# A change to a kernel

A Trainium2 kernel in raw Bass. Each change is traced through the code before it is run; then its result is given, and at the end why.

## The inputs

The reference program's inputs, by name, type and shape:

~~~text
L0_attn_hidden_states: float32 [2, 1024, 512]
L0_attn_Wq: float32 [384, 512]
L0_attn_Wk: float32 [384, 512]
L0_attn_Wv: float32 [384, 512]
L0_attn_Wo: float32 [512, 384]
L0_attn_Wb: float32 [6, 512]
L0_attn_Wa: float32 [6, 512]
L0_attn_Wg: float32 [384, 512]
L0_attn_conv_q: float32 [384, 4]
L0_attn_conv_k: float32 [384, 4]
L0_attn_conv_v: float32 [384, 4]
L0_attn_o_norm_w: float32 [64]
L0_attn_A_log: float32 [6]
L0_attn_dt_bias: float32 [6]
L0_ffn_gate_W_packed: int32 [4096, 256]
L0_ffn_gate_scales: float32 [4096, 16]
L0_ffn_up_W_packed: int32 [4096, 256]
L0_ffn_up_scales: float32 [4096, 16]
L0_ffn_down_W_packed: int32 [512, 2048]
L0_ffn_down_scales: float32 [512, 128]
L1_attn_wq_d: float32 [512, 64]
L1_attn_wkv_d: float32 [512, 64]
L1_attn_wq_u: float32 [64, 256]
L1_attn_wk_u: float32 [64, 256]
L1_attn_wv_u: float32 [64, 512]
L1_attn_wo: float32 [512, 512]
L1_ffn_w_gate: float32 [512, 2048]
L1_ffn_w_up: float32 [512, 2048]
L1_ffn_w_down: float32 [2048, 512]
~~~

## The kernel

This version passes the check below. Parts that the changes do not touch are left out, as marked.

~~~python
from contextlib import ExitStack
import numpy as np
import concourse.bass as bass
from concourse import mybir
F32 = mybir.dt.float32
F32R = mybir.dt.float32r
F16 = mybir.dt.float16
BF16 = mybir.dt.bfloat16
I32 = mybir.dt.int32
ALU = mybir.AluOpType
ACT = mybir.ActivationFunctionType
AX = mybir.AxisListType
P = 128
BATCH, SEQ, DIM = 2, 1024, 512
TOKENS = BATCH * SEQ
TILES = TOKENS // P
KT = DIM // P
TB = 512
# ... lines 19 to 21 left out
class Scope:
    def __init__(self, nc, prefix):
        self.nc, self.prefix, self.stack, self.sems = nc, prefix, ExitStack(), []
# ... lines 25 to 32 left out
    def sb(self, name, shape, dt=F32):
        return self.stack.enter_context(self.nc.sbuf_tensor(f"{self.prefix}_{name}", shape, dt))
    def ps(self, name, shape, dt=F32):
        return self.stack.enter_context(self.nc.psum_tensor(f"{self.prefix}_{name}", shape, dt))
    def sem(self, name):
        self.sems.append(self.nc.alloc_semaphore(name=f"{self.prefix}_{name}"))
        return self.sems[-1]
    def block(self):
        return self.stack.enter_context(self.nc.Block())
def matmul3(pe, out, w_hi, w_lo, x_hi, x_lo, start, stop):
    pe.matmul(out, w_hi, x_hi, start=start, stop=False)
    pe.matmul(out, w_hi, x_lo, start=False, stop=False)
    return pe.matmul(out, w_lo, x_hi, start=False, stop=stop)
# ... lines 46 to 55 left out
        normed = s.sb("normed", [P, 2, DIM])
        turned = [s.ps(f"turned{b}", [P, KT, P]) for b in range(2)]
        stats_done, moments, rstd_done = s.sem("stats_done"), s.sem("moments"), s.sem("rstd_done")
        const_ready = s.sem("const_ready")
        normed_done, turned_done = s.sem("normed_done"), s.sem("turned_done")
        hi_done, lo_done = s.sem("hi_done"), s.sem("lo_done")
        block = s.block()
        @block.gpsimd
        def _(pool):
            pool.memset(power[:], -0.5).then_inc(const_ready, 1)
            pool.wait_ge(const_ready, 1)
            pool.wait_ge(moments, 7)
            pool.tensor_tensor(rstd[:], var[:], power[:], ALU.pow).then_inc(rstd_done, 1)
# ... lines 69 to 90 left out
            def low(i, b):
                dve.wait_ge(hi_done, i + 1)
                cols = bass.ts(i, P)
                dve.tensor_tensor(feat_lo[:, :, cols], turned[b][:], feat_hi[:, :, cols].bitcast(F32),
                                  ALU.subtract).then_inc(lo_done, 1)
# ... lines 96 to 101 left out
        def _(pe):
            pe.sem_inc(turned_done, 2)
            with pe.Fori(0, TILES // 2) as i:
                for b in range(2):
                    pe.wait_ge(normed_done, 2 * i + b + 1)
                    pe.wait_ge(lo_done, 2 * i + b + 1)
                    for kt in range(KT):
                        last = pe.transpose(turned[b][:, kt, :], normed[:, b, feature_tiles(kt)], ident[:])
                    last.then_inc(turned_done, 1)
        @block.scalar
        def _(act):
            with act.Fori(0, TILES // 2) as i:
                for b in range(2):
                    act.wait_ge(turned_done, 2 * i + b + 3)
                    act.copy(feat_hi[:, :, bass.ts(2 * i + b, P)], turned[b][:]).then_inc(hi_done, 1)
# ... lines 117 to 124 left out
        scale = s.sb("scale", [P, FP4_COLS])
# ... lines 126 to 136 left out
        loaded = s.sem("loaded")
# ... lines 138 to 143 left out
        block = s.block()
# ... lines 145 to 286 left out
            def body(it, last):
                for t in range(STEPS):
                    n = STEPS * it + t
                    if not (last and t == STEPS - 1):
                        nxt = t + 1
                        gate_up(n + 1, 2 * it + nxt // BLOCKS, (nxt // BLOCKS) % 2, nxt % BLOCKS)
                    down(n, t // BLOCKS, t)
# ... lines 294 to 298 left out
KEY = HEADS0 * HEAD_DIM0
CT = KEY // P
CHUNK = P
CHUNKS = SEQ // CHUNK
BH = BATCH * HEADS0
# ... lines 304 to 310 left out
    return np.ascontiguousarray(np.stack([np.asarray(m, np.float32) for m in out], 1))
# ... lines 312 to 322 left out
        arrived = s.sem("arrived")
# ... lines 324 to 327 left out
        block = s.block()
        @block.sync
        def _(sp):
            sp.dma_start(taps[:], conv_w.rearrange("p i t -> p (i t)")).then_inc(arrived, 16)
            for tile in range(CT):
                for q in range(3):
                    if tile:
                        sp.wait_ge(w_lo_done, 3 * (tile - 1) + q + 1)
                    sp.dma_start(w32[q][:], w_qkv[tile, q]).then_inc(arrived_w[q], 16)
        @block.gpsimd
        def _(pool):
            pool.memset(padded[:, :, 0:CONV - 1], 0.0).then_inc(zeroed, 1)
# ... lines 340 to 414 left out
        rows = s.sb("rows", [P, KEY + 2 * HEADS0])
# ... lines 416 to 420 left out
        arrived = s.sem("arrived")
# ... lines 422 to 425 left out
        block = s.block()
        @block.sync
        def _(sp):
            sp.dma_start(w32[:], w_gate.rearrange("k p n -> p k n")).then_inc(arrived, 16)
            sp.dma_start(rows[:], head_rows.partition_broadcast(P)).then_inc(arrived, 16)
        @block.gpsimd
        def _(pool):
            with pool.Fori(0, TILES // 2) as i:
                for b in range(2):
                    pool.wait_ge(product_done, 2 * i + b + 1)
                    cols = bass.ts(2 * i + b, P)
                    pool.tensor_copy(tile_hi[:, b], feat_hi[:, :, cols]).then_inc(tiled, 1)
                    pool.tensor_copy(tile_lo[:, b], feat_lo[:, :, cols]).then_inc(tiled, 1)
# ... lines 439 to 499 left out
def delta_rule(nc, stream, ident, mask, hidden, qkv, beta, decay, w_out):
    with Scope(nc, "dr") as s:
# ... lines 502 to 519 left out
        att = s.sb("att", [P, BH, P])
# ... lines 521 to 528 left out
        arrived, residual_in = s.sem("arrived"), s.sem("residual_in")
# ... lines 530 to 532 left out
        turned, sums_done, dlog_done, fm_turned, kk_done, qk_done, t0_turned = (
            s.sem(x) for x in ("turned", "sums_done", "dlog_done", "fm_turned", "kk_done", "qk_done", "t0_turned"))
        y_ps, z_ps, w_ps, u_ps, o_ps, state_ps, o_turned, out_ps = (
            s.sem(x) for x in ("y_ps", "z_ps", "w_ps", "u_ps", "o_ps", "state_ps", "o_turned", "out_ps"))
# ... lines 537 to 539 left out
        summed, normed, scaled, small, a_done, att_done, tt_done, y_done, t_done = (
            s.sem(x) for x in ("summed", "normed", "scaled", "small", "a_done", "att_done", "tt_done", "y_done", "t_done"))
# ... lines 542 to 544 left out
        block = s.block()
# ... lines 546 to 566 left out
        def _(sp):
            sp.dma_start(w32, w_out.rearrange("(k p) n -> p k n", p=P)).then_inc(arrived, 16)
            with sp.Fori(0, CHUNKS) as c:
                for b in range(BATCH):
                    sp.wait_ge(gated, 2 * c + b + 1)
                    rows = hidden[bass.ds((b * CHUNKS + c) * P, P), :]
                    sp.dma_start(stream[:, tile_of(b, c), :], rows).then_inc(residual_in, 16)
# ... lines 574 to 639 left out
        def _(dve):
# ... lines 641 to 644 left out
            with dve.Fori(0, CHUNKS) as c:
# ... lines 646 to 724 left out
                for b in range(BATCH):
                    dve.wait_ge(out_ps, 2 * c + b + 1)
                    row = stream[:, tile_of(b, c), :]
                    bank = banks[(7, 0)[b]][:].rearrange("p (o n) -> p o n", o=1)
                    dve.tensor_tensor(row, row, bank, ALU.add).then_inc(written, 1)
        @block.tensor
        def _(pe):
            pe.wait_ge(w_lo_done, 1)
            pe.wait_ge(const_done, 2)
            with pe.Fori(0, CHUNKS) as c:
# ... lines 735 to 761 left out
                for kind, done in ((0, kk_done), (1, qk_done)):
                    pe.wait_ge(fm_done, 6 * c + 6)
                    for i in (0, 1, 2, 3, 4, 5, 6, 7, 8, 10, 9, 11):
                        b, h = divmod(i, HEADS0)
                        bank, col = (i % 2, i // 2) if i < 8 else (2, i - 8)
# ... lines 767 to 780 left out
                for level in range(LEVELS):
# ... lines 782 to 793 left out
                    for f in range(FOURS):
                        pe.wait_ge(y_done, FOURS * (LEVELS * c + level) + f + 1)
                        for j in range(4):
                            i = 4 * f + j
                            cols = slice(j * P, (j + 1) * P)
# ... lines 799 to 839 left out
                for b in range(BATCH):
# ... lines 841 to 844 left out
                    last.then_inc(out_ps, 1)
# ... lines 846 to 855 left out
HEADS1, HALF, HEAD_DIM1, LATENT = 16, 16, 32, 64
QUAD = 4
QUADS = HEADS1 // QUAD
QTILES = SEQ // P
STACK = 4 * HALF
def latents(nc, feat_hi, feat_lo, w_down, w_value, lat_hi, lat_lo, values):
    with Scope(nc, "lat") as s:
        wd32 = s.sb("wd32", [P, KT, P])
        wv32 = s.sb("wv32", [P, DIM])
        wd_hi, wd_lo = s.sb("wd_hi", [P, KT, P], F32R), s.sb("wd_lo", [P, KT, P], F32R)
        wv_hi, wv_lo = s.sb("wv_hi", [P, DIM], F32R), s.sb("wv_lo", [P, DIM], F32R)
        lat_ps = [s.ps(f"lat{b}", [P, TB]) for b in range(2)]
        val_ps = [s.ps(f"val{b}", [P, DIM]) for b in range(2)]
        arrived = s.sem("arrived")
        w_hi_done, w_lo_done = s.sem("w_hi_done"), s.sem("w_lo_done")
        lat_done, val_done = s.sem("lat_done"), s.sem("val_done")
        hi_done, lo_done = s.sem("hi_done"), s.sem("lo_done")
# ... lines 873 to 878 stand in the diff
            sp.dma_start(wv32[KV, :], w_value).then_inc(arrived, 16)
        @block.scalar
        def _(act):
            act.wait_ge(arrived, 32)
            act.copy(wd_hi[:], wd32[:]).then_inc(w_hi_done, 1)
            act.copy(wv_hi[KV, :], wv32[KV, :]).then_inc(w_hi_done, 1)
            for b in range(BLOCKS):
                act.wait_ge(lat_done, b + 1)
# ... lines 887 to 893 stand in the diff
            dve.wait_ge(w_hi_done, 2)
            dve.tensor_tensor(wd_lo[:], wd32[:], wd_hi[:].bitcast(F32), ALU.subtract).then_inc(w_lo_done, 1)
            dve.tensor_tensor(wv_lo[KV, :], wv32[KV, :], wv_hi[KV, :].bitcast(F32),
                              ALU.subtract).then_inc(w_lo_done, 1)
            for b in range(BLOCKS):
                dve.wait_ge(hi_done, b + 1)
                cols = slice(b * TB, (b + 1) * TB)
                dve.tensor_tensor(lat_lo[:, cols], lat_ps[b % 2][:], lat_hi[:, cols].bitcast(F32),
# ... lines 902 to 909 stand in the diff
            pe.wait_ge(w_lo_done, 2)
            for b in range(BLOCKS):
                if b >= 2:
                    pe.wait_ge(lo_done, b - 1)
                cols = slice(b * TB, (b + 1) * TB)
                for kt in range(KT):
                    last = matmul3(pe, lat_ps[b % 2][:], wd_hi[:, kt, :], wd_lo[:, kt, :],
                                   feat_hi[:, kt, cols], feat_lo[:, kt, cols], kt == 0, kt == KT - 1)
                last.then_inc(lat_done, 1)
            for i in range(TILES):
                if i % SUB == 0:
                    pe.wait_ge(lo_done, i // SUB + 1)
                if i >= 2:
                    pe.wait_ge(val_lo_done, i - 1)
# ... lines 924 to 1143 stand in the diff
        w32 = s.sb("w32", [P, kts, DIM])
        w_hi, w_lo = s.sb("w_hi", [P, kts, DIM], F32R), s.sb("w_lo", [P, kts, DIM], F32R)
        source = s.sb("source", [P, 2, width])
        x_hi, x_lo = s.sb("x_hi", [P, 2, kts, P], F32R), s.sb("x_lo", [P, 2, kts, P], F32R)
        turned = [s.ps(f"turned{b}", [P, kts, P]) for b in range(2)]
        out_ps = [s.ps(f"out{b}", [P, DIM]) for b in range(2)]
        arrived, w_hi_done, w_lo_done = s.sem("arrived"), s.sem("w_hi_done"), s.sem("w_lo_done")
        source_done, turned_done = s.sem("source_done"), s.sem("turned_done")
        hi_done, lo_done, out_done, added = (s.sem(x) for x in ("hi_done", "lo_done", "out_done", "added"))
        block = s.block()
        @block.sync
        def _(sp):
# ... lines 1156 to 1165 stand in the diff
            act.copy(w_hi[:], w32[:]).then_inc(w_hi_done, 1)
            with act.Fori(0, TILES // 2) as i:
                for b in range(2):
                    act.wait_ge(turned_done, 2 * i + b + 3)
                    act.wait_ge(out_done, 2 * i + b + 1)
                    act.copy(x_hi[:, b], turned[b][:]).then_inc(hi_done, 1)
        @block.vector
        def _(dve):
            dve.wait_ge(w_hi_done, 1)
            dve.tensor_tensor(w_lo[:], w32[:], w_hi[:].bitcast(F32), ALU.subtract).then_inc(w_lo_done, 1)
            dve.sem_inc(lo_done, 2)
            dve.sem_inc(added, 2)
            with dve.Fori(0, TILES // 2) as i:
                for b in range(2):
                    dve.wait_ge(hi_done, 2 * i + b + 1)
                    dve.tensor_tensor(x_lo[:, b], turned[b][:], x_hi[:, b].bitcast(F32),
                                      ALU.subtract).then_inc(lo_done, 1)
                for b in range(2):
                    dve.wait_ge(out_done, 2 * i + b + 3)
                    tile = stream[:, bass.ds(2 * i + b, 1), :]
                    dve.tensor_tensor(tile, tile, out_ps[b][:], ALU.add).then_inc(added, 1)
        @block.tensor
        def _(pe):
            pe.sem_inc(turned_done, 2)
            pe.sem_inc(out_done, 2)
            pe.wait_ge(w_lo_done, 1)
            with pe.Fori(0, TILES // 2) as i:
                for b in range(2):
                    pe.wait_ge(source_done, 2 * i + b + 1)
                    pe.wait_ge(lo_done, 2 * i + b + 1)
                    for k in range(kts):
                        last = pe.transpose(turned[b][:, k, :], source[:, b, k * P:(k + 1) * P], ident[:])
                    last.then_inc(turned_done, 1)
                for b in range(2):
                    pe.wait_ge(lo_done, 2 * i + b + 3)
                    pe.wait_ge(added, 2 * i + b + 1)
                    for k in range(kts):
                        last = matmul3(pe, out_ps[b][:], x_hi[:, b, k, :], x_lo[:, b, k, :],
# ... lines 1204 to 1220 stand in the diff
def sparse_feed_forward(nc, stream, feat_hi, feat_lo, weights):
    with Scope(nc, "sp") as s:
        WIDE = 4 * DIM
        staged = [s.sb(f"staged{b}", [P, WIDE]) for b in range(2)]
        w_hi = [s.sb(f"w_hi{q}", [P, WIDE], F32R) for q in range(3)]
        w_lo = [s.sb(f"w_lo{q}", [P, WIDE], F32R) for q in range(3)]
        silu = s.sb("silu", [P, 2, TB])
        hidden = s.sb("hidden", [P, 4, TB])
        size = s.sb("size", [P, 4, TB])
        beats = s.sb("beats", [P, 6, TB], BF16)
        wins = s.sb("wins", [P, 4, TB], BF16)
        h_hi = s.sb("h_hi", [P, 4, TB], F32R)
        h_lo = s.sb("h_lo", [P, 4, TB], F32R)
        gate_ps = [s.ps(f"gate{b}", [P, TB]) for b in range(2)]
        up_ps = [s.ps(f"up{b}", [P, TB]) for b in range(2)]
        down_ps = [s.ps(f"down{b}", [P, DIM]) for b in range(SUB)]
        arrived = [s.sem(f"arrived{q}") for q in range(3)]
# ... lines 1238 to 1243 left out
        block = s.block()
        @block.sync
        def _(sp):
            def load(group, part, slot):
                sp.dma_start(staged[slot][:], weights[bass.ds(group, 1), part, :, :]
                             .rearrange("g p c -> (g p) c")).then_inc(arrived[part], 16)
# ... lines 1250 to 1261 left out
        def _(dve):
# ... lines 1263 to 1269 left out
            def add(n, tb):
# ... lines 1271 to 1274 left out
            def body(g, first, last):
# ... lines 1276 to 1318 left out
        def _(act):
# ... lines 1320 to 1323 left out
            def body(g, last):
# ... lines 1325 to 1351 left out
        def _(pe):
            pe.sem_inc(down_done, SUB)
            def gate_up(n, g, tb):
                pe.wait_ge(w_hi_done, 3 * g + 2)
                pe.wait_ge(w_lo_done, 3 * g + 2)
                cols = slice(tb * TB, (tb + 1) * TB)
# ... lines 1358 to 1380 left out
            def body(g, last):
                for tb in range(BLOCKS):
                    n = BLOCKS * g + tb
                    nxt = tb + 1
                    if not (last and nxt == BLOCKS):
                        gate_up(n + 1, g + nxt // BLOCKS, nxt % BLOCKS)
                    down(n, g, tb)
# ... lines 1388 to 1394 left out
        stream = s.sb("stream", [P, TILES, DIM])
        ident = s.sb("ident", [P, P])
        arrived, stored = s.sem("arrived"), s.sem("stored")
# ... lines 1398 to 1401 left out
                def _(sp):
                    sp.dma_start(stream[:], hidden.rearrange("(i p) d -> p i d", p=P)).then_inc(arrived, 16)
                    sp.dma_start(ident[:], ident_in).then_inc(arrived, 16)
                    sp.dma_start(mask[:], masks_in).then_inc(arrived, 16)
                    sp.wait_ge(arrived, 48)
# ... lines 1407 to 1418 left out
            def _(sp):
                sp.dma_start(out.rearrange("(i p) d -> p i d", p=P), stream[:]).then_inc(stored, 16)
                sp.wait_ge(stored, 16)
def rotary_tables():
    inverse = (1.0 / 10000.0 ** (np.arange(0, HALF, 2, dtype=np.float32) / HALF)).astype(np.float32)
# ... lines 1424 to 1453 left out
        at = slice(side * LATENT, (side + 1) * LATENT)
        for which, cols in enumerate((w, w[..., swapped])):
# ... lines 1456 to 1486 left out
~~~

## The check

Each version is built for the chip and then run in the instruction-level simulator with its race detector on. The run must end, and the outputs must be finite and agree with the reference within bounds. A version can fail by a data race, a semaphore race, a deadlock, NaN or inf, wrong values, a read of memory that it has not written, or a refusal by the build. The simulator fills memory that was never written with NaN and refuses most reads of bytes that still belong to an earlier tile.

## Change 1, to the kernel above

~~~diff
--- before.py
+++ after.py
@@ -873,6 +873,9 @@
         val_hi_done, val_lo_done = s.sem("val_hi_done"), s.sem("val_lo_done")
         block = s.block()
         KV = slice(LATENT, 2 * LATENT)
+        def values_of(i, half):
+            b, tile = divmod(i, QTILES)
+            return values[:, QUADS * b:QUADS * (b + 1), tile, :, half * HEAD_DIM1:(half + 1) * HEAD_DIM1]
         @block.sync
         def _(sp):
             sp.dma_start(wd32[:], w_down.rearrange("(k p) n -> p k n", p=P)).then_inc(arrived, 16)
@@ -887,7 +890,7 @@
                 act.copy(lat_hi[:, b * TB:(b + 1) * TB], lat_ps[b % 2][:]).then_inc(hi_done, 1)
             for i in range(TILES):
                 act.wait_ge(val_done, i + 1)
-                act.copy(values[:, i, :, 0, :], val_ps[i % 2][:].rearrange("p (h d) -> p h d", h=HEADS1))\
+                act.copy(values_of(i, 0), val_ps[i % 2][:].rearrange("p (q h d) -> p q h d", q=QUADS, h=QUAD))\
                    .then_inc(val_hi_done, 1)
         @block.vector
         def _(dve):
@@ -902,8 +905,8 @@
                                   ALU.subtract).then_inc(lo_done, 1)
             for i in range(TILES):
                 dve.wait_ge(val_hi_done, i + 1)
-                dve.tensor_tensor(values[:, i, :, 1, :], val_ps[i % 2][:].rearrange("p (h d) -> p h d", h=HEADS1),
-                                  values[:, i, :, 0, :].bitcast(F32), ALU.subtract).then_inc(val_lo_done, 1)
+                dve.tensor_tensor(values_of(i, 1), val_ps[i % 2][:].rearrange("p (q h d) -> p q h d", q=QUADS, h=QUAD),
+                                  values_of(i, 0).bitcast(F32), ALU.subtract).then_inc(val_lo_done, 1)
         @block.tensor
         def _(pe):
             pe.wait_ge(w_hi_done, 2)
@@ -924,220 +927,324 @@
                 cols = slice(i * P, (i + 1) * P)
                 matmul3(pe, val_ps[i % 2][:], lat_hi[KV, cols], lat_lo[KV, cols], wv_hi[KV, :], wv_lo[KV, :],
                         True, True).then_inc(val_done, 1)
-def softmax_heads(nc, ident, lat_hi, lat_lo, values, w_up, cos_sin, mixed):
-    with Scope(nc, "att") as s:
-        wu32 = s.sb("wu32", [P, 2 * P])
-        wu_hi, wu_lo = s.sb("wu_hi", [P, 2 * P], F32R), s.sb("wu_lo", [P, 2 * P], F32R)
+def rotated_heads(nc, lat_hi, lat_lo, w_up, cos_sin, rotated):
+    with Scope(nc, "rot") as s:
+        wu32 = s.sb("wu32", [P, QUADS, 2 * P])
+        wu_hi, wu_lo = s.sb("wu_hi", [P, QUADS, 2 * P], F32R), s.sb("wu_lo", [P, QUADS, 2 * P], F32R)
         tables = s.sb("tables", [P, 2, SEQ])
-        rot_hi, rot_lo = s.sb("rot_hi", [P, SEQ], F32R), s.sb("rot_lo", [P, SEQ], F32R)
-        q_stack = [s.sb(f"q_stack{b}", [P, SEQ], F32R) for b in range(2)]
-        k_stack = [s.sb(f"k_stack{b}", [P, SEQ], F32R) for b in range(2)]
-        head_values = s.sb("head_values", [P, 2, QTILES, 2 * HEAD_DIM1], F32R)
-        probs = s.sb("probs", [P, 2, SEQ])
-        part = probs
-        rot = part[:, 0, :]
-        pt_hi, pt_lo = s.sb("pt_hi", [P, 2, QTILES, P], F32R), s.sb("pt_lo", [P, 2, QTILES, P], F32R)
-        neg_max, total, inverse = s.sb("neg_max", [P, 4]), s.sb("total", [P, 4]), s.sb("inverse", [P, 4])
-        high_part = s.sb("high_part", [P, 2, HEAD_DIM1])
-        scores = [s.ps(f"scores{b}", [P, 2, TB]) for b in range(2)]
-        turned = [s.ps(f"turned{b}", [P, 4, P]) for b in range(2)]
-        out_ps = [s.ps(f"out{b}", [P, 2 * HEAD_DIM1]) for b in range(2)]
-        arrived = s.sem("arrived")
-        quad_arrived = s.sem("quad_arrived")
-        wu_hi_done, wu_lo_done = s.sem("wu_hi_done"), s.sem("wu_lo_done")
+        part = s.sb("part", [P, 2, SEQ])
+        rot = s.sb("rot", [P, 2, SEQ])
+        rot_hi, rot_lo = s.sb("rot_hi", [P, 2, SEQ], F32R), s.sb("rot_lo", [P, 2, SEQ], F32R)
+        product = [s.ps(f"product{b}", [P, 2, TB]) for b in range(4)]
+        arrived, wu_hi_done, wu_lo_done = s.sem("arrived"), s.sem("wu_hi_done"), s.sem("wu_lo_done")
         proj_done, part_done, rot_done = s.sem("proj_done"), s.sem("part_done"), s.sem("rot_done")
-        rot_hi_done, rot_lo_done = s.sem("rot_hi_done"), s.sem("rot_lo_done")
-        stacked = [s.sem(f"stacked{b}") for b in range(2)]
-        score_done, max_done, exp_done = s.sem("score_done"), s.sem("max_done"), s.sem("exp_done")
-        turned_done, hi_done, lo_done = s.sem("turned_done"), s.sem("hi_done"), s.sem("lo_done")
-        out_done, inverse_done, high_part_done, normed = (s.sem(x) for x in ("out_done", "inverse_done", "high_part_done", "normed"))
-        values_ready = s.sem("values_ready")
+        rot_hi_done, rot_lo_done, stored = s.sem("rot_hi_done"), s.sem("rot_lo_done"), s.sem("stored")
         block = s.block()
-        TPI = QUAD * QTILES
-        STACK_DMAS = 2 * 2 * 4
         def passes(engine, body):
             with engine.Fori(0, BATCH) as b:
-                with engine.Fori(0, QUADS) as quad:
+                for quad in range(QUADS):
                     body(QUADS * b + quad, b, quad)
         @block.sync
         def _(sp):
+            sp.dma_start(wu32[:], w_up.rearrange("q p n -> p q n")).then_inc(arrived, 16)
             sp.dma_start(tables[:], cos_sin).then_inc(arrived, 16)
-            sp.sem_inc(stacked[1], 16 * STACK_DMAS)
-            def stack(n, pair):
-                for j in (2 * pair, 2 * pair + 1):
-                    for m in range(4):
-                        rows = slice((j % 2) * STACK + m * HALF, (j % 2) * STACK + (m + 1) * HALF)
-                        for first, dst, low in ((0, q_stack[pair], m >= 2), (LATENT, k_stack[pair], m % 2)):
-                            src = (rot_lo if low else rot_hi)[first + j * HALF:first + (j + 1) * HALF, :]
-                            sp.dma_start(dst[rows, :].bitcast(F32), src.bitcast(F32)).then_inc(stacked[pair], 16)
+            sp.sem_inc(stored, 64)
+            for n in range(BATCH * QUADS):
+                for which, half, done in ((0, rot_hi, rot_hi_done), (1, rot_lo, rot_lo_done)):
+                    sp.wait_ge(done, n + 1)
+                    sp.dma_start(rotated[n, which], half[:, n % 2, :].bitcast(F32)).then_inc(stored, 16)
+            sp.wait_ge(stored, 32 * BATCH * QUADS + 64)
+        @block.tensor
+        def _(pe):
+            pe.sem_inc(proj_done, 4)
+            pe.wait_ge(wu_lo_done, 1)
             def body(n, b, quad):
-                sp.wait_ge(wu_lo_done, n + 1)
-                sp.dma_start(wu32[:], w_up[bass.ds(quad, 1), :, :].rearrange("q p n -> (q p) n")).then_inc(quad_arrived, 16)
-                sp.wait_ge(rot_lo_done, n + 1)
-                sp.wait_ge(score_done, TPI * n + TPI // 2)
-                stack(n, 0)
-                sp.wait_ge(score_done, TPI * n + TPI)
-                stack(n, 1)
-            passes(sp, body)
+                for x in range(2):
+                    pe.wait_ge(part_done, 2 * n + x + 1)
+                    bank = product[2 * (quad % 2) + x]
+                    for half in range(2):
+                        cols = bass.ds(b * SEQ + half * TB, TB)
+                        last = matmul3(pe, bank[:, half, :], wu_hi[:, quad, x * P:(x + 1) * P],
+                                       wu_lo[:, quad, x * P:(x + 1) * P], lat_hi[:, cols], lat_lo[:, cols], True, True)
+                    last.then_inc(proj_done, 1)
+            passes(pe, body)
+        @block.vector
+        def _(dve):
+            dve.wait_ge(wu_hi_done, 1)
+            dve.tensor_tensor(wu_lo[:], wu32[:], wu_hi[:].bitcast(F32), ALU.subtract).then_inc(wu_lo_done, 1)
+            dve.sem_inc(part_done, 4)
+            def body(n, b, quad):
+                for x in range(2):
+                    dve.wait_ge(proj_done, 2 * n + x + 5)
+                    dve.wait_ge(rot_done, n + 1)
+                    dve.tensor_tensor(part[:, x, :], product[2 * (quad % 2) + x][:].rearrange("p a t -> p (a t)"),
+                                      tables[:, x, :], ALU.mult).then_inc(part_done, 1)
+                dve.wait_ge(rot_hi_done, n + 1)
+                dve.tensor_tensor(rot_lo[:, quad % 2, :], rot[:, quad % 2, :], rot_hi[:, quad % 2, :].bitcast(F32),
+                                  ALU.subtract).then_inc(rot_lo_done, 1)
+            passes(dve, body)
         @block.gpsimd
         def _(pool):
+            pool.sem_inc(rot_done, 1)
             def body(n, b, quad):
-                for j in range(QUAD):
-                    pool.wait_ge(out_done, TPI * n + QTILES * (j + 1))
-                    src = values[:, bass.ts(b, QTILES), bass.ds(QUAD * quad + j, 1), :, :]
-                    pool.tensor_copy(head_values[:, j % 2, :, :].rearrange("p t (a d) -> p t a d", a=2),
-                                     src.rearrange("p t h a d -> p t (h a) d")).then_inc(values_ready, 1)
+                pool.wait_ge(part_done, 2 * n + 6)
+                pool.wait_ge(stored, 32 * n + 32)
+                pool.tensor_tensor(rot[:, quad % 2, :], part[:, 0, :], part[:, 1, :], ALU.add).then_inc(rot_done, 1)
             passes(pool, body)
         @block.scalar
         def _(act):
+            act.wait_ge(arrived, 32)
+            act.copy(wu_hi[:], wu32[:]).then_inc(wu_hi_done, 1)
+            def body(n, b, quad):
+                act.wait_ge(rot_done, n + 2)
+                act.copy(rot_hi[:, quad % 2, :], rot[:, quad % 2, :]).then_inc(rot_hi_done, 1)
+            passes(act, body)
+OUT_ROWS = 2 * HEAD_DIM1 + 1
+OUT_COLS = OUT_ROWS + 1
+LOW_POOL = 640
+AHEAD = QTILES + 2
+def softmax_heads(nc, ident, values, rotated, mixed):
+    with Scope(nc, "att") as s:
+        q_stack = [s.sb(f"q_stack{j}", [P, SEQ], F32R) for j in range(QUAD)]
+        k_stack = [s.sb(f"k_stack{j}", [P, SEQ], F32R) for j in range(QUAD)]
+        top = [s.sb(f"top{b}", [P, STACK + QTILES]) for b in range(2)]
+        head_values = s.sb("head_values", [P, 2, QTILES, OUT_COLS], F32R)
+        probs = s.sb("probs", [P, 2, SEQ])
+        p_hi, p_lo = s.sb("p_hi", [P, 2, SEQ], F32R), s.sb("p_lo", [P, 2, SEQ], F32R)
+        out_t = s.sb("out_t", [P, 2, TB])
+        inverse = s.sb("inverse", [P, QTILES])
+        parts = s.sb("parts", [P, 2, QTILES, HEAD_DIM1])
+        q_scores, k_scores = s.ps("q_scores", [P, 2, TB]), s.ps("k_scores", [P, 2, TB])
+        out_ps = [s.ps(f"out{b}", [P, TB]) for b in range(2)]
+        turned = s.ps("turned", [P, 2, TB])
+        loaded = [s.sem(f"loaded{j}") for j in range(QUAD)]
+        ones_done = s.sem("ones_done")
+        a_done, max_done, top_turned, top_done = (s.sem(x) for x in ("a_done", "max_done", "top_turned", "top_done"))
+        b_done, exp_done, hi_done, lo_dve, lo_pool = (s.sem(x) for x in ("b_done", "exp_done", "hi_done", "lo_dve", "lo_pool"))
+        values_ready, out_done, copied_act, copied_dve = (s.sem(x) for x in ("values_ready", "out_done", "copied_act", "copied_dve"))
+        out_turned, inverse_done, parts_done, mixed_done = (s.sem(x) for x in ("out_turned", "inverse_done", "parts_done", "mixed_done"))
+        block = s.block()
+        PASSES = BATCH * QUADS
+        T = QTILES
+        TOP = slice(STACK, STACK + T)
+        def passes(engine, body):
+            body(0, True, False)
+            with engine.Fori(1, PASSES - 1) as n:
+                body(n, False, False)
+            body(PASSES - 1, False, True)
+        @block.sync
+        def _(sp):
+            for n in range(PASSES):
+                for j in range(QUAD):
+                    if n:
+                        sp.wait_ge(b_done, T * (QUAD * (n - 1) + j + 1))
+                    for first, dst, which, copies in ((0, q_stack[j], 0, 0), (0, q_stack[j], 1, 0),
+                                                      (LATENT, k_stack[j], 0, P * SEQ), (LATENT, k_stack[j], 1, P * SEQ)):
+                        at = rotated[n, 0 if copies else which, first + HALF * j:first + HALF * (j + 1), :]
+                        src = bass.AP(tensor=at.tensor, offset=at.offset, ap=[[copies, 2], [SEQ, HALF], [1, SEQ]])
+                        rows = slice(which * STACK // 2, (which + 1) * STACK // 2)
+                        sp.dma_start(dst[rows, :].bitcast(F32), src).then_inc(loaded[j], 16)
+        @block.gpsimd
+        def _(pool):
+            for b in range(2):
+                pool.memset(top[b][:], 0.0).then_inc(ones_done, 1)
+            for j in range(QUAD):
+                pool.memset(k_stack[j][TOP, :].bitcast(F32), 1.0).then_inc(ones_done, 1)
+            pool.memset(head_values[:, :, :, 2 * HEAD_DIM1:].bitcast(F32), 1.0).then_inc(ones_done, 1)
+            def values_of(n, j, buffer):
+                pool.tensor_copy(head_values[:, buffer, :, 0:2 * HEAD_DIM1],
+                                 values[:, bass.ds(n, 1), :, j, :].rearrange("p o t d -> p (o t) d"))\
+                    .then_inc(values_ready, 1)
+            def low(n, j, t):
+                at = T * (QUAD * n + j) + t
+                pool.wait_ge(hi_done, at + 1)
+                pool.tensor_tensor(p_lo[:, t % 2, 0:LOW_POOL], probs[:, t % 2, 0:LOW_POOL],
+                                   p_hi[:, t % 2, 0:LOW_POOL].bitcast(F32), ALU.subtract).then_inc(lo_pool, 1)
+            def add_parts(n, j):
+                g = QUAD * n + j
+                pool.wait_ge(parts_done, 2 * g + 2)
+                dst = mixed[:, bass.ds(n, 1), :, HEAD_DIM1 * j:HEAD_DIM1 * (j + 1)].rearrange("p o t d -> p (o t) d")
+                pool.tensor_tensor(dst, parts[:, 0], parts[:, 1], ALU.add).then_inc(mixed_done, 1)
+            def body(n, first, last):
+                for j in range(QUAD):
+                    g = QUAD * n + j
+                    for t in range(T):
+                        low(n, j, t)
+                        if t == 1 and not (last and j == QUAD - 1):
+                            if not (first and j == 0):
+                                pool.wait_ge(out_done, T * g)
+                            values_of(n + (j + 1) // QUAD, (j + 1) % QUAD, (j + 1) % 2)
+                        if t == 4 and not (first and j == 0):
+                            add_parts(n + (j - 1) // QUAD, (j - 1) % QUAD)
+            values_of(0, 0, 0)
+            passes(pool, body)
+            add_parts(PASSES - 1, QUAD - 1)
+        @block.scalar
+        def _(act):
             act.preload_act_table(ACT.Exp)
-            act.sem_inc(exp_done, 4)
-            def weights(n, quad):
-                act.wait_ge(proj_done, 2 * n + 2)
-                act.wait_ge(quad_arrived, 16 * n + 16)
-                act.copy(wu_hi[:], wu32[:]).then_inc(wu_hi_done, 1)
-            def exps(n, t):
-                at = TPI * n + t
-                act.wait_ge(max_done, at + 1)
-                act.wait_ge(turned_done, 2 * (at + 1))
-                act.wait_ge(inverse_done, at + 1)
-                act.activation(probs[:, t % 2, :], scores[t % 2][:], ACT.Exp, bias=neg_max[:, t % 4:t % 4 + 1],
-                               accum_out=total[:, t % 4:t % 4 + 1]).then_inc(exp_done, 1)
-            def highs(n, t):
-                at = TPI * n + t
-                act.wait_ge(out_done, at + QTILES * 2 - 1)
-                for half in range(2):
-                    act.wait_ge(turned_done, 2 * at + half + 5)
-                    act.copy(pt_hi[:, t % 2, 4 * half:4 * half + 4, :], turned[half][:]).then_inc(hi_done, 1)
-            def body(n, b, quad):
-                weights(n, quad)
-                act.wait_ge(rot_done, n + 1)
-                act.wait_ge(stacked[1], 16 * STACK_DMAS * (n + 1))
-                act.copy(rot_hi[:], rot).then_inc(rot_hi_done, 1)
-                for t in range(TPI):
-                    exps(n, t)
-                    if t:
-                        highs(n, t - 1)
-                highs(n, TPI - 1)
+            def copy_out(g, first):
+                act.wait_ge(out_done, T * (g + 1))
+                if not first:
+                    act.wait_ge(out_turned, g)
+                act.copy(out_t[0:OUT_COLS, 0, :], out_ps[0][0:OUT_COLS, :]).then_inc(copied_act, 1)
+            def body(n, first, last):
+                for j in range(QUAD):
+                    g = QUAD * n + j
+                    for t in range(T):
+                        at = T * g + t
+                        early = first and j == 0
+                        act.wait_ge(b_done, at + 1)
+                        if not (early and t < 2):
+                            act.wait_ge(lo_dve, at - 1)
+                            act.wait_ge(lo_pool, at - 1)
+                        act.activation(probs[:, t % 2, :], k_scores[:], ACT.Exp).then_inc(exp_done, 1)
+                        if t == 1 and not early:
+                            copy_out(g - 1, first and j == 1)
+                        act.wait_ge(exp_done, at + 1)
+                        if not (early and t < 2):
+                            act.wait_ge(out_done, at - 1)
+                        act.copy(p_hi[:, t % 2, :], probs[:, t % 2, :]).then_inc(hi_done, 1)
             passes(act, body)
+            copy_out(QUAD * PASSES - 1, False)
         @block.vector
         def _(dve):
-            dve.sem_inc(inverse_done, 4)
-            dve.sem_inc(lo_done, 2)
-            dve.sem_inc(normed, 2)
-            def maxima(n, t):
-                at = TPI * n + t
-                dve.wait_ge(score_done, at + TPI + 1)
-                dve.wait_ge(exp_done, at + 1)
-                dve.tensor_reduce(neg_max[:, t % 4:t % 4 + 1], scores[t % 2][:], AX.XY, ALU.max,
+            dve.wait_ge(ones_done, 2)
+            def maximum(g, buffer, t, first):
+                if t == 0 and not first:
+                    dve.wait_ge(top_turned, g - 1)
+                dve.wait_ge(a_done, T * g + t + 1)
+                dve.tensor_reduce(top[buffer][:, STACK + t:STACK + t + 1], q_scores[:], AX.XY, ALU.max,
                                   negate=True).then_inc(max_done, 1)
-            def lows(n, t):
-                at = TPI * n + t
-                for half in range(2):
-                    dve.wait_ge(hi_done, 2 * at + half + 1)
-                    dve.tensor_tensor(pt_lo[:, t % 2, 4 * half:4 * half + 4, :], turned[half][:],
-                                      pt_hi[:, t % 2, 4 * half:4 * half + 4, :].bitcast(F32),
-                                      ALU.subtract).then_inc(lo_done, 1)
-                dve.wait_ge(exp_done, at + 5)
-                dve.reciprocal(inverse[:, t % 4:t % 4 + 1], total[:, t % 4:t % 4 + 1]).then_inc(inverse_done, 1)
-            def normalise_out(n, b, quad, t):
-                at = TPI * n + t
-                dve.wait_ge(out_done, at + 2 * QTILES + 1)
-                dve.wait_ge(inverse_done, at + 5)
-                dve.wait_ge(normed, at + 1)
-                scale = inverse[:, t % 4:t % 4 + 1]
-                dve.tensor_scalar(high_part[:, t % 2, :], out_ps[t % 2][:, 0:HEAD_DIM1], scale, None,
-                                  ALU.mult).then_inc(high_part_done, 1)
-                dve.wait_ge(high_part_done, at + 1)
-                j, tile = t // QTILES, t % QTILES
-                dst = mixed[:, bass.ds(QTILES * b + tile, 1), bass.ds(P * quad + HEAD_DIM1 * j, HEAD_DIM1)]
-                dve.scalar_tensor_tensor(out=dst, in0=out_ps[t % 2][:, HEAD_DIM1:], scalar=scale,
-                                         in1=high_part[:, t % 2, :], op0=ALU.mult, op1=ALU.add).then_inc(normed, 1)
-            def body(n, b, quad):
-                dve.wait_ge(wu_hi_done, n + 1)
-                dve.tensor_tensor(wu_lo[:], wu32[:], wu_hi[:].bitcast(F32),
-                                  ALU.subtract).then_inc(wu_lo_done, 1)
+            def spread_top(g, j):
+                dve.wait_ge(top_turned, g + 1)
+                tile = turned[TOP, 0, 0:P].unsqueeze(1).broadcast_to([T, T, P])
+                own = ident[TOP, TOP].unsqueeze(2).broadcast_to([T, T, P])
+                dve.tensor_tensor(q_stack[j][TOP, :].rearrange("r (t q) -> r t q", t=T), tile, own,
+                                  ALU.mult).then_inc(top_done, 1)
+            def low(at, buffer):
+                dve.wait_ge(hi_done, at + 1)
+                dve.tensor_tensor(p_lo[:, buffer, LOW_POOL:], probs[:, buffer, LOW_POOL:],
+                                  p_hi[:, buffer, LOW_POOL:].bitcast(F32), ALU.subtract).then_inc(lo_dve, 1)
+            def copy_out(g, first):
+                dve.wait_ge(out_done, T * (g + 1))
+                if not first:
+                    dve.wait_ge(out_turned, g)
+                dve.tensor_copy(out_t[0:OUT_COLS, 1, :], out_ps[1][0:OUT_COLS, :]).then_inc(copied_dve, 1)
+            def normalise_out(g, first):
+                dve.wait_ge(out_turned, g + 1)
+                out = turned[:, :, 0:T // 2 * OUT_COLS].rearrange("p a (t d) -> p a t d", d=OUT_COLS)
+                by_tile = "p (a t) d -> p a t d"
+                if not first:
+                    dve.wait_ge(parts_done, 2 * g)
+                    dve.wait_ge(mixed_done, g)
+                dve.reciprocal(inverse[:].rearrange("p (a t) -> p a t", a=2), out[:, :, :, OUT_ROWS - 1])\
+                   .then_inc(inverse_done, 1)
+                dve.wait_ge(inverse_done, g + 1)
+                spread = inverse[:].unsqueeze(2).broadcast_to([P, T, HEAD_DIM1]).rearrange(by_tile, a=2)
                 for x in range(2):
-                    dve.wait_ge(proj_done, 2 * n + x + 3)
-                    dve.tensor_tensor(part[:, x, :], scores[x][:].rearrange("p a t -> p (a t)"), tables[:, x, :],
-                                      ALU.mult).then_inc(part_done, 1)
-                dve.wait_ge(part_done, 2 * n + 2)
-                dve.tensor_tensor(rot, part[:, 0, :], part[:, 1, :], ALU.add).then_inc(rot_done, 1)
-                dve.wait_ge(rot_hi_done, n + 1)
-                dve.tensor_tensor(rot_lo[:], rot, rot_hi[:].bitcast(F32), ALU.subtract).then_inc(rot_lo_done, 1)
-                maxima(n, 0)
-                for t in range(TPI):
-                    if t + 1 < TPI:
-                        maxima(n, t + 1)
-                    if t:
-                        lows(n, t - 1)
-                    if t >= 2:
-                        normalise_out(n, b, quad, t - 2)
-                lows(n, TPI - 1)
-                normalise_out(n, b, quad, TPI - 2)
-                normalise_out(n, b, quad, TPI - 1)
-            dve.sem_inc(wu_lo_done, 1)
-            dve.wait_ge(arrived, 16)
+                    dve.tensor_tensor(parts[:, x].rearrange(by_tile, a=2),
+                                      out[:, :, :, HEAD_DIM1 * x:HEAD_DIM1 * (x + 1)], spread,
+                                      ALU.mult).then_inc(parts_done, 1)
+            def body(n, first, last):
+                for j in range(QUAD):
+                    g = QUAD * n + j
+                    early = first and j == 0
+                    for t in range(T):
+                        if not (early and t == 0):
+                            low(T * g + t - 1, (t - 1) % 2)
+                        ahead, tile = divmod(t + AHEAD, T)
+                        if t == 1 and not early:
+                            copy_out(g - 1, first and j == 1)
+                        if not (last and j + ahead >= QUAD):
+                            maximum(g + ahead, (j + ahead) % 2, tile, first and j + ahead < 2)
+                        if t == 3 and not early:
+                            normalise_out(g - 1, first and j == 1)
+                        if t == 6 and not (last and j == QUAD - 1):
+                            spread_top(g + 1, (j + 1) % QUAD)
+            for t in range(T):
+                maximum(0, 0, t, True)
+            spread_top(0, 0)
+            for t in range(AHEAD - T):
+                maximum(1, 1, t, True)
             passes(dve, body)
+            low(T * QUAD * PASSES - 1, 1)
+            copy_out(QUAD * PASSES - 1, False)
+            normalise_out(QUAD * PASSES - 1, False)
         @block.tensor
         def _(pe):
-            pe.sem_inc(score_done, TPI)
-            pe.sem_inc(out_done, 2 * QTILES)
-            pe.sem_inc(turned_done, 4)
-            pe.sem_inc(proj_done, 2)
-            def score(n, t):
-                at = TPI * n + t
-                j, tile = t // QTILES, t % QTILES
-                if t % (2 * QTILES) == 0:
-                    pair = j // 2
-                    pe.wait_ge(stacked[pair], 16 * STACK_DMAS * (n + 1 + pair))
-                if t >= 2:
-                    pe.wait_ge(exp_done, at + 3)
-                rows = slice((j % 2) * STACK, (j % 2 + 1) * STACK)
+            pe.wait_ge(ones_done, 2 + QUAD + 1)
+            def query_scores(g, n, j, t, first):
+                if t == 0:
+                    pe.wait_ge(loaded[j], 64 * (n + 1))
+                if not (first and t == 0):
+                    pe.wait_ge(max_done, T * g + t)
                 for half in range(2):
-                    last = pe.matmul(scores[t % 2][:, half, :], q_stack[j // 2][rows, tile * P:(tile + 1) * P],
-                                     k_stack[j // 2][rows, half * TB:(half + 1) * TB], start=True, stop=True)
-                last.then_inc(score_done, 1)
-            def turn(n, t):
-                at = TPI * n + t
-                pe.wait_ge(exp_done, at + 5)
+                    last = pe.matmul(q_scores[:, half, :], q_stack[j][0:STACK, t * P:(t + 1) * P],
+                                     k_stack[j][0:STACK, half * TB:(half + 1) * TB], start=True, stop=True)
+                last.then_inc(a_done, 1)
+            def turn_top(g, buffer, first):
+                pe.wait_ge(max_done, T * (g + 1))
+                if not first:
+                    pe.wait_ge(parts_done, 2 * (g - 1))
+                pe.transpose(turned[0:STACK + T, 0, 0:P], top[buffer][:], ident[:]).then_inc(top_turned, 1)
+            def key_scores(g, j, t, first):
+                if t == 0:
+                    pe.wait_ge(top_done, g + 1)
+                if not (first and t == 0):
+                    pe.wait_ge(exp_done, T * g + t)
                 for half in range(2):
-                    pe.wait_ge(lo_done, 2 * at + half + 1)
-                    for k in range(4):
-                        at_key = (4 * half + k) * P
-                        last = pe.transpose(turned[half][:, k, :], probs[:, t % 2, at_key:at_key + P], ident[:])
-                    last.then_inc(turned_done, 1)
-            def output(n, t):
-                at = TPI * n + t
-                j = t // QTILES
-                if t % QTILES == 0:
-                    pe.wait_ge(values_ready, QUAD * n + j + 1)
-                pe.wait_ge(lo_done, 2 * at + 4)
-                pe.wait_ge(normed, at + 1)
-                for k in range(QTILES):
-                    for half in (pt_hi, pt_lo):
-                        last = pe.matmul(out_ps[t % 2][:], half[:, t % 2, k, :], head_values[:, j % 2, k, :],
-                                         start=(k == 0 and half is pt_hi), stop=(k == QTILES - 1 and half is pt_lo))
+                    last = pe.matmul(k_scores[:, half, :], k_stack[j][0:STACK + T, t * P:(t + 1) * P],
+                                     q_stack[j][0:STACK + T, half * TB:(half + 1) * TB], start=True, stop=True)
+                last.then_inc(b_done, 1)
+            def output(g, buffer, t, first):
+                at = T * g + t
+                if t == 0:
+                    pe.wait_ge(values_ready, g + 1)
+                    if not first:
+                        pe.wait_ge(copied_act, g)
+                        pe.wait_ge(copied_dve, g)
+                pe.wait_ge(hi_done, at + 1)
+                pe.wait_ge(lo_dve, at + 1)
+                pe.wait_ge(lo_pool, at + 1)
+                for which, part in enumerate((p_hi, p_lo)):
+                    for half in range(2):
+                        last = pe.matmul(out_ps[half][0:OUT_COLS, :], head_values[:, buffer, t, :],
+                                         part[:, t % 2, half * TB:(half + 1) * TB],
+                                         start=(t == 0 and which == 0), stop=(t == T - 1 and which == 1))
                 last.then_inc(out_done, 1)
-            def body(n, b, quad):
-                pe.wait_ge(wu_lo_done, n + 2)
-                for x in range(2):
-                    for half in range(2):
-                        cols = bass.ds(b * SEQ + half * TB, TB)
-                        last = matmul3(pe, scores[x][:, half, :], wu_hi[:, x * P:(x + 1) * P],
-                                       wu_lo[:, x * P:(x + 1) * P], lat_hi[:, cols], lat_lo[:, cols], True, True)
-                    last.then_inc(proj_done, 1)
-                pe.wait_ge(part_done, 2 * n + 2)
-                score(n, 0)
-                score(n, 1)
-                for t in range(TPI):
-                    if t + 2 < TPI:
-                        score(n, t + 2)
-                    turn(n, t)
-                    if t:
-                        output(n, t - 1)
-                output(n, TPI - 1)
+            def turn_out(g):
+                pe.wait_ge(copied_act, g + 1)
+                pe.wait_ge(copied_dve, g + 1)
+                for t in range(T):
+                    half, at = divmod(t, T // 2)
+                    last = pe.transpose(turned[:, half, at * OUT_COLS:(at + 1) * OUT_COLS],
+                                        out_t[0:OUT_COLS, half, at * P:(at + 1) * P], ident[0:OUT_COLS, 0:OUT_COLS])
+                last.then_inc(out_turned, 1)
+            def body(n, first, last):
+                for j in range(QUAD):
+                    g = QUAD * n + j
+                    early = first and j == 0
+                    for t in range(T):
+                        ahead, tile = divmod(t + AHEAD, T)
+                        if not (last and j + ahead >= QUAD):
+                            query_scores(g + ahead, n + (j + ahead) // QUAD, (j + ahead) % QUAD, tile, False)
+                        if t == 6 and not (last and j == QUAD - 1):
+                            turn_top(g + 1, (j + 1) % 2, early)
+                        if not (last and j == QUAD - 1 and t == T - 1):
+                            key_scores(g + (t + 1) // T, (j + (t + 1) // T) % QUAD, (t + 1) % T, False)
+                        if not (early and t == 0):
+                            output(g + (t - 1) // T, (j + (t - 1) // T) % 2, (t - 1) % T, early)
+                        if t == 2 and not early:
+                            turn_out(g - 1)
+            for t in range(T):
+                query_scores(0, 0, 0, t, True)
+            turn_top(0, 0, True)
+            for t in range(AHEAD - T):
+                query_scores(1, 0, 1, t, False)
+            key_scores(0, 0, 0, True)
             passes(pe, body)
+            output(QUAD * PASSES - 1, 1, T - 1, False)
+            turn_out(QUAD * PASSES - 1)
 def project_out(nc, prefix, stream, ident, mixed, w_out, width):
     kts = width // P
     with Scope(nc, prefix) as s:
@@ -1156,10 +1263,14 @@
             sp.dma_start(w32[:], w_out.rearrange("(k p) n -> p k n", p=P)).then_inc(arrived, 16)
         @block.gpsimd
         def _(pool):
-            with pool.Fori(0, TILES // 2) as i:
-                for b in range(2):
-                    pool.wait_ge(turned_done, 2 * i + b + 1)
-                    pool.tensor_copy(source[:, b, :], mixed[:, bass.ds(2 * i + b, 1), :]).then_inc(source_done, 1)
+            with pool.Fori(0, BATCH) as sequence:
+                with pool.Fori(0, QTILES // 2) as pair:
+                    for b in range(2):
+                        tile = 2 * pair + b
+                        pool.wait_ge(turned_done, QTILES * sequence + tile + 1)
+                        src = mixed[:, bass.ts(sequence, QUADS), bass.ds(tile, 1), :].rearrange("p q o d -> p (q o) d")
+                        pool.tensor_copy(source[:, b, :].rearrange("p (q d) -> p q d", q=QUADS), src)\
+                            .then_inc(source_done, 1)
         @block.scalar
         def _(act):
             act.wait_ge(arrived, 16)
@@ -1204,17 +1315,19 @@
                                        w_hi[:, k, :], w_lo[:, k, :], k == 0, k == kts - 1)
                     last.then_inc(out_done, 1)
 def latent_attention(nc, stream, ident, w_down, w_value, w_up, cos_sin, w_out):
+    rotated = nc.dram_tensor("rotated", (BATCH * QUADS, 2, P, SEQ), F32).ap()
     with Scope(nc, "la") as keep:
-        lat_hi, lat_lo = keep.sb("lat_hi", [P, TOKENS], F32R), keep.sb("lat_lo", [P, TOKENS], F32R)
-        with Scope(nc, "lav") as kv:
-            values = kv.sb("values", [P, TILES, HEADS1, 2, HEAD_DIM1], F32R)
+        values = keep.sb("values", [P, BATCH * QUADS, QTILES, QUAD, 2 * HEAD_DIM1], F32R)
+        with Scope(nc, "lal") as l:
+            lat_hi, lat_lo = l.sb("lat_hi", [P, TOKENS], F32R), l.sb("lat_lo", [P, TOKENS], F32R)
             with Scope(nc, "laf") as f:
                 feat_hi, feat_lo = f.sb("feat_hi", [P, KT, TOKENS], F32R), f.sb("feat_lo", [P, KT, TOKENS], F32R)
                 normalise(nc, "n1a", stream, ident, feat_hi, feat_lo, feature_tiles_plain)
                 latents(nc, feat_hi, feat_lo, w_down, w_value, lat_hi, lat_lo, values)
-            mixed = kv.sb("mixed", [P, TILES, DIM])
-            softmax_heads(nc, ident, lat_hi, lat_lo, values, w_up, cos_sin, mixed)
-            project_out(nc, "po1", stream, ident, mixed, w_out, DIM)
+            rotated_heads(nc, lat_hi, lat_lo, w_up, cos_sin, rotated)
+        mixed = keep.sb("mixed", [P, BATCH * QUADS, QTILES, QUAD * HEAD_DIM1])
+        softmax_heads(nc, ident, values, rotated, mixed)
+        project_out(nc, "po1", stream, ident, mixed, w_out, DIM)
 SPARSE_HIDDEN = 2048
 SPARSE_GROUP = 4 * P
 SPARSE_GROUPS = SPARSE_HIDDEN // SPARSE_GROUP
~~~

### Trace

1. Hunks in order.
 - `values_of` and the two `values` writes use layout [P, 8, 8, 4, 64].
 - `rotated_heads` replaces the projection half of `softmax_heads`. It adds four two-bank `product` tiles, double `rot`, `rot_hi` and `rot_lo`, the DRAM tensor `rotated`, and semaphore `stored`.
 - `softmax_heads` is rewritten with stacks of 64+8 rows, `top`, transposed scores, transposed output, and `loaded[j]` and others.
 - `project_out` gathers `mixed` by quad.
 - `latent_attention` moves scopes and adds `rotated`.

2. Values layout. Tile i=0 gives b=0, tile 0 and quads 0..3. Tile 15 gives b=1, tile 7 and quads 4..7. Each destination is [P,4,4,32], and so is the `val_ps` view, 512 elements either way. Pool later reads `values[:, bass.ds(n, 1), :, j, :]`, which is [P,8,64], high half then low. Writer and reader agree.

3. Space. In softmax: values 64 KiB, mixed 32, stream 32, stacks 32, probs 8, p_hi/p_lo 16, out_t 4, head_values about 4.1, parts 2, small tiles about 1. The sum is near 196 KiB, below about 208. PSUM: 4+4+4+4 KiB = 16 KiB, all eight banks. `product` is 4 × 4 KiB = 16 KiB. Both fit.

4. Projection banks. PE waits `part_done` 2n+x+1 with 4 seeded. At n=0, x=0 it needs 1. At n=2 it needs 5, the first product of n=0, which used the same bank. At n=7, x=1 it needs 16, which is 4 plus the twelve of passes 0..5. DVE waits `proj_done` 2n+x+5 over a seed of 4, which is this product. `part` is rewritten after `rot_done` n+1 over a seed of 1, so after the pool's add n-1. Tables and weights are covered by `act.wait_ge(arrived, 32)` and then `wu_hi_done`. These close.

5. The DMAs out. SP seeds `sp.sem_inc(stored, 64)`, then per n issues hi after `rot_hi_done` n+1 and lo after `rot_lo_done` n+1, each `.then_inc(stored, 16)`. Pool guards buffer reuse with `pool.wait_ge(stored, 32 * n + 32)`.
 - n=0 needs 32 and n=1 needs 64, both met by the seed alone.
 - n=2 needs 96, meant to be 64 + 16 (0hi) + 16 (0lo).
 - n=7 needs 256, meant to be 64 plus the twelve DMAs of passes 0..5.

6. Can another DMA supply part of the 96? DMA 1hi is issued once `rot_hi_done` is 2. That needs `rot_done` 3, the pool's add of n=1, whose wait of 64 was met by the seed. SP never waits on `stored` inside its loop. So 0hi, 0lo, 1hi and even 1lo can all be outstanding when the pool waits for 96. Any two completions, for example 0hi and 1hi, give 96 while 0lo still reads `rot_lo[:, 0]`.

7. Does the common SP queue order them? The Trainium skill's DMA page says completion is not FIFO per issuing engine, and that two DMAs in flight sharing one semaphore can fill each other's count. Nothing else holds the buffer. After the pool's add for n=2, `act.copy(rot_hi[:, quad % 2, :], ...)` and the DVE write of `rot_lo[:, 0]` follow with only `rot_done` and `rot_hi_done`. The wait for 96 can therefore be met by increments other than the two it stands for, and an overwrite of a DMA source would follow. It recurs for n=3..7. The last `sp.wait_ge(stored, 320)` is the full total, 64 + 16·16, so it is sound.

8. Stack loads. `loaded[j]` takes four DMAs per pass, and PE waits for 64(n+1), all of them. The next pass's loads follow `b_done` T(4(n-1)+j+1), after PE has waited for the earlier total. No mix arises. Rows 0..31 of q are hi,hi and 32..63 lo,lo, while k is hi,lo twice: the four products of the split. The partition-side destination is a plain [32,1024].

9. Rows 64..71. `top` columns 64+t hold negated maxima. The transpose writes partitions 0..71, and `spread_top` multiplies by `ident[TOP, TOP]`, so query tile t meets only its own maximum. The k rows hold 1.0. Only one DVE input is in PSUM. `top` columns 0..63 are zeroed before DVE, which waits `ones_done` 2. PE waits 7 = 2+4+1 memsets. Every byte has a writer.

10. Does `turned` bank 0 clash between `turn_top` and `turn_out`? `turn_top(g+1)` at t=6 waits `parts_done` 2g, so `normalise_out(g-1)` has read it. `turn_top(1)` skips that wait, but PE earlier waited `top_done` 1. `turn_out(g-1)` waits `copied_dve` g, a DVE copy issued after `spread_top(g)` in a strict FIFO engine. Ordered.

11. Steady state for deadlock. PE step t needs `max_done` from DVE step t-1. That DVE step needs the query scores of PE step t-1 and hi(t-2), made from the key scores of PE step t-3. At t=1, ACT does exp 1 and then `copy_out`, which needs output 7 of g-1, issued at PE step 0. PE's output(g,0) at step 1 then waits `copied_act` and `copied_dve` g, both reachable. Pool `values_of` waits `out_done` T·g, also step 0. In the last pass, queries, maxima, top and key work are skipped under matching conditions. No cycle shows.

12. Reuse of `probs`, `p_hi` and `p_lo`: exp(at) waits both lows of at-2, and hi(at) waits `out_done` at-1. Pool writes 0..639 and DVE the rest. `head_values` buffer (g+1)%2 was last read by g-1, covered by `out_done` T·g. `parts` and `inverse` wait `mixed_done` g and `parts_done` 2g. Row 64 is the sum, and `OUT_ROWS - 1` is 64.

13. `project_out`: tile i waits `turned_done` i+1 over a seed of 2, so the two-slot `source` is free. Columns come out as 128·quad+32·j+d, as before.

14. Weighing. The softmax pipeline holds on every count tried. The fault is the pool's wait on `stored`, where increments of up to four DMAs outstanding on one semaphore are interchangeable from n=2 on. It is met before softmax begins, and the ambiguous wait comes ahead of the overwrite it would permit, so a semaphore race is the expected first report. The residual doubt is whether the detector treats one queue's DMAs as completing in order.

Verdict before the run: it fails with a semaphore race (chance of passing: 27 in 100).

### Result

The version failed with a semaphore race.

~~~text
SemaphoreRace: Pool (I-5947) waits for semaphore $110 rot_stored >= 96, which can be met by SP (I-5676) (incremented it to 80), SP (I-5678) (incremented it to 96) and also by SP (I-5680) (incremented it to 112), SP (I-5682) (incremented it to 128): on hardware the wait may pass after either.
~~~

## Trying a fix

Steps 5 to 7 found this. The 80 and 96 of I-5676 and I-5678 are `0hi` and `0lo`, counted over the seed of 64; the 112 and 128 of I-5680 and I-5682 are `1hi` and `1lo`, free to supply the pool's 96 at n=2. Each buffer needs its own semaphore.

~~~diff
--- before.py
+++ after.py
@@ -939,5 +939,6 @@
         arrived, wu_hi_done, wu_lo_done = s.sem("arrived"), s.sem("wu_hi_done"), s.sem("wu_lo_done")
         proj_done, part_done, rot_done = s.sem("proj_done"), s.sem("part_done"), s.sem("rot_done")
-        rot_hi_done, rot_lo_done, stored = s.sem("rot_hi_done"), s.sem("rot_lo_done"), s.sem("stored")
+        rot_hi_done, rot_lo_done = s.sem("rot_hi_done"), s.sem("rot_lo_done")
+        stored = [s.sem(f"stored{x}") for x in range(2)]
         block = s.block()
         def passes(engine, body):
@@ -949,10 +950,12 @@
             sp.dma_start(wu32[:], w_up.rearrange("q p n -> p q n")).then_inc(arrived, 16)
             sp.dma_start(tables[:], cos_sin).then_inc(arrived, 16)
-            sp.sem_inc(stored, 64)
+            for x in range(2):
+                sp.sem_inc(stored[x], 32)
             for n in range(BATCH * QUADS):
                 for which, half, done in ((0, rot_hi, rot_hi_done), (1, rot_lo, rot_lo_done)):
                     sp.wait_ge(done, n + 1)
-                    sp.dma_start(rotated[n, which], half[:, n % 2, :].bitcast(F32)).then_inc(stored, 16)
-            sp.wait_ge(stored, 32 * BATCH * QUADS + 64)
+                    sp.dma_start(rotated[n, which], half[:, n % 2, :].bitcast(F32)).then_inc(stored[n % 2], 16)
+            for x in range(2):
+                sp.wait_ge(stored[x], 16 * BATCH * QUADS + 32)
         @block.tensor
         def _(pe):
@@ -989,5 +992,5 @@
             def body(n, b, quad):
                 pool.wait_ge(part_done, 2 * n + 6)
-                pool.wait_ge(stored, 32 * n + 32)
+                pool.wait_ge(stored[quad % 2], 64 * b + 32 * (quad // 2) + 32)
                 pool.tensor_tensor(rot[:, quad % 2, :], part[:, 0, :], part[:, 1, :], ALU.add).then_inc(rot_done, 1)
             passes(pool, body)
~~~

At n=2 the pool waits for 64 on `stored[0]`: the seed of 32 plus `0hi` and `0lo`. The next increment there is `2hi`, issued only after the pool's add of n=2, so it is ordered after the wait. Pass 7 needs 128, and each final total is 32 + 8·16 = 160. One semaphore more is used. The main risk is a fault in the long softmax rewrite that the first report hid, though its printed counts close. Chance of passing: 77 in 100.

The patched version failed with a data race.

~~~text
RaceCondition: Serialization hazard (Pool instruction with Q7 core 4 writing SBUF partitions 64-79 then Pool instruction with Q7 core 0 writing SBUF partitions 64-79): the earlier instruction is Pool instruction #152 and engine Pool is only synchronized with Pool instructions through #150 when the current instruction issues; two Q7 cores both reading, or both writing, the same 16 SBUF partitions at the same time can corrupt data and hang the Pool engine (seen on trn2 hardware). Make the Pool engine wait for the earlier instruction's completion before it issues the current one.
Earlier instruction:
I-6175 :  PL Memset out=[dt.float32@att_top1_set:[[72, 128], [1, 72]]] mode=Const constant=0  update:S[att_ones_done]++1
Current instruction:
I-6176 :  PL Memset out=[dt.float32@att_k_stack0_set+65536:[[1024, 8], [1, 1024]]] mode=Const constant=1065353216  update:S[att_ones_done]++1
~~~

### A second try, on top of the first

The `stored` report is gone, and a fault that it hid now shows. Instruction #152, I-6175, clears `att_top1` over 128 partitions, so its core 4 writes 64-79. I-6176 fills rows 64 to 71 of `att_k_stack0`; its cores are counted from start partition 64, so core 0 writes there. The pool is synchronized only through #150, since `block.gpsimd` has no wait between the memsets. The change added rows `TOP` and these fills. The slip recurs at the `head_values` memset, which starts at partition 0 and puts core 4 on 64-79 again, after the four `k_stack` fills. A repair needs the pool to wait at both switches of start partition: for 2 after the two `top` memsets, and for 2 + `QUAD` = 6 before `head_values`. Among the `k_stack` fills the core is the same.

~~~diff
--- before.py
+++ after.py
@@ -1052,6 +1052,8 @@
             for b in range(2):
                 pool.memset(top[b][:], 0.0).then_inc(ones_done, 1)
+            pool.wait_ge(ones_done, 2)
             for j in range(QUAD):
                 pool.memset(k_stack[j][TOP, :].bitcast(F32), 1.0).then_inc(ones_done, 1)
+            pool.wait_ge(ones_done, 2 + QUAD)
             pool.memset(head_values[:, :, :, 2 * HEAD_DIM1:].bitcast(F32), 1.0).then_inc(ones_done, 1)
             def values_of(n, j, buffer):
~~~

The wait for 2 covers both `top` memsets and the wait for 6 all four fills, so cores 4 and 0 never share partitions 64-79. Each wait counts only earlier increments and the later ones are ordered after it, so DVE's wait for 2 and PE's for 7 stay sound. The other printed pool instructions of this stage start at partition 0. No deadlock can arise from these waits; a third hidden fault in the softmax pipeline is the main doubt. Chance of passing: 77 in 100.

The patched version passed the check.

The pass shows no further fault that the check reports behind the two. It covers the repaired reuse waits and the softmax and `project_out` hunks together; none was tested alone, and the patched version was not run on a chip. The patch cures both faults. It gives up only the overlap of the pool's setup memsets where the start partition changes, and costs one more semaphore. The printed lines show no other place to mend.

## Why change 1 failed

The first fault rests on the Trainium skill's DMA page: completion is not FIFO per issuing engine, and two DMAs in flight on one semaphore can fill each other's count. Before the change, ACT rewrote `rot_hi` only after `act.wait_ge(stacked[1], 16 * STACK_DMAS * (n + 1))`. SP issued the next DMAs on that semaphore only behind its wait for `rot_lo_done` of the following pass, so after ACT's wait there, and every count was a full total.

A chip could be harmed too. Nothing orders the DMA engines among themselves: those that are ahead can post their increments for `1hi` and `1lo` while a slower engine still reads its share of `0lo`. An early pass then lets `rot_lo[:, 0]` be rewritten while its DMA still reads it.

The second fault has another rule. In a Pool compute instruction the Q7 cores are counted from the operand's start partition, and consecutive Pool instructions are no barrier between cores. Two of them whose operands start at different partitions can therefore put two cores on the same 16 partitions, a hazard that is real on trn2 even where the two tiles are separate. Before the change the pool's part of `softmax_heads` held only copies over all partitions, where each core kept its own sixteen.

The trace in hindsight. Steps 5 to 7 decided the first report. It also settles the doubt left in step 14, whether the detector treats one queue's DMAs as completing in order: it does not. The example in step 6 is false for a chip: these DMAs have one shape and one queue, and on each engine the increment of `1hi` is a write that comes after the earlier reads of `0lo`, so `1hi` cannot complete in full while `0lo` still reads. The count of 96 is instead reached early by a mix of increments from engines that are ahead. The trace missed a second fault. Step 9 counted the seven memsets and found a writer for every byte, but did not ask which Q7 core writes which partitions, and so passed over the change of start partition from 0 to 64 and back. The patched version passed, so the reuse waits for n=3 to 7 and the closings of steps 8 to 13 for softmax and `project_out` drew no report either.

To carry over. When a two-slot buffer is drained by DMAs that share one counting semaphore, list at each reuse wait every DMA already issued. If the next slot's DMAs can be in flight without having been issued after a wait for this slot's, a count short of the full total does not prove this slot's have finished, even from one queue. For consecutive Pool instructions, compare the start partitions too: where they differ so that two different cores would both read, or both write, the same 16 partitions, wait for the earlier one, even if the tiles do not overlap.
